# Reordering the drain of the software pipeline: the last tiles' transposes, residual, convolution and hi/lo splits on the tensor, vector and scalar engines

A Trainium2 kernel in raw Bass, reviewed for correctness before it was run.

## The reference

~~~python
import numpy as np
import jax
import jax.numpy as jnp
def _softmax(x, axis=-1):
    return jax.nn.softmax(x, axis=axis)
def _gelu(x):
    return jax.nn.gelu(x, approximate=True)
def _silu(x):
    return jax.nn.silu(x)
def _sigmoid(x):
    return jax.nn.sigmoid(x)
def _layernorm(x, axis=-1, eps=1e-05):
    m = jnp.mean(x, axis=axis, keepdims=True)
    v = jnp.var(x, axis=axis, keepdims=True)
    return (x - m) / jnp.sqrt(v + eps)
def _scatter_add(tgt, idx, src, axis=0):
    return tgt.at[idx].add(src)
def _segment_sum(src, seg, n):
    return jax.ops.segment_sum(src, seg, n)
kernel_name = 'mk_adaln_ffn_d2_seqx_r8_380e8b'
def setup_inputs(seed: int=0):
    np.random.seed(seed)
    _w = jnp.asarray
    def _rec_inputs():
        import jax
        import jax.numpy as jnp
        _rk = jax.random.key(seed)
        x = -0.000125 + 0.9999 * jax.random.normal(jax.random.fold_in(_rk, 1), (128, 32, 512), jnp.float32)
        _lenS = 32 - jax.random.randint(jax.random.fold_in(_rk, 7), (128,), 0, max(1, 32 // 4) + 1, jnp.int32)
        _lenS2 = 32 - jax.random.randint(jax.random.fold_in(_rk, 8), (128,), 0, max(1, 32 // 4) + 1, jnp.int32)
        cond_128 = 0.0061147 + 1.02565 * jax.random.normal(jax.random.fold_in(_rk, 11), (128, 128), jnp.float32)
        fside_S_0 = -0.022604 + 0.987366 * jax.random.normal(jax.random.fold_in(_rk, 12), (32,), jnp.float32)
        return (x, cond_128, fside_S_0)
    x, cond_128, fside_S_0 = _rec_inputs()
    def _L0_cond_setup():
        import jax, jax.numpy as jnp
        import numpy as np
        K = 8
        T = 1.0
        D_EMBD = 128
        IN_C = 32
        OUT_C = 32
        BS = 32
        H = 512
        HID = 128
        key = jax.random.key(seed)
        ks = jax.random.split(key, 10)
        s = lambda fan_in: 1.0 / np.sqrt(fan_in)
        return {'x': jax.random.normal(ks[0], (BS, IN_C, H), dtype=jnp.float32), 'embedding': jax.random.normal(ks[1], (BS, D_EMBD), dtype=jnp.float32), 'W0': jax.random.normal(ks[2], (D_EMBD, HID), dtype=jnp.float32) * s(D_EMBD), 'b0': jnp.zeros((HID,), dtype=jnp.float32), 'W1': jax.random.normal(ks[3], (HID, HID), dtype=jnp.float32) * s(HID), 'b1': jnp.zeros((HID,), dtype=jnp.float32), 'W2': jax.random.normal(ks[4], (HID, K), dtype=jnp.float32) * s(HID), 'b2': jnp.zeros((K,), dtype=jnp.float32), 'weight': jax.random.normal(ks[5], (K, OUT_C, IN_C, 1), dtype=jnp.float32) * s(IN_C), 'bias_k': jax.random.normal(ks[6], (K, OUT_C), dtype=jnp.float32) * 0.1}
    _L0_cond_all = _L0_cond_setup()
    _L0_cond_in = {k: v for k, v in _L0_cond_all.items() if k in ('W0', 'b0', 'W1', 'b1', 'W2', 'b2', 'weight', 'bias_k')}
    del _L0_cond_all
    def _L0_ffn_setup():
        import jax, jax.numpy as jnp
        import numpy as np
        SCALING = 16.0 / 8.0
        GAMMA = 1.0
        EPS = 1e-12
        key = jax.random.key(seed)
        ks = jax.random.split(key, 8)
        B, T, H, O = (4, 256, 512, 512)
        E_tot, E_act, r = (16, 4, 8)
        return {'x': jax.random.normal(ks[0], (B, T, H), jnp.float32), 'W_base': jax.random.normal(ks[1], (O, H), jnp.float32) * 0.02, 'b_base': jax.random.normal(ks[2], (O,), jnp.float32) * 0.02, 'lora_A': jax.random.normal(ks[3], (E_tot, r, H), jnp.float32) * 0.02, 'lora_B': jax.random.normal(ks[4], (E_tot, O, r), jnp.float32) * 0.02, 'router_W': jax.random.normal(ks[5], (E_tot, H), jnp.float32) * 0.02, 'router_b': jax.random.normal(ks[6], (E_tot,), jnp.float32) * 0.02, 'domain_prior': jax.random.uniform(ks[7], (E_tot,), jnp.float32), 'active': jnp.arange(E_act, dtype=jnp.int32)}
    _L0_ffn_all = _L0_ffn_setup()
    _L0_ffn_in = {k: v for k, v in _L0_ffn_all.items() if k in ('W_base', 'b_base', 'lora_A', 'lora_B', 'router_W', 'router_b', 'domain_prior', 'active')}
    del _L0_ffn_all
    def _L1_cond_setup():
        import jax, jax.numpy as jnp
        import numpy as np
        from jax import lax
        N, C_IN, L = (32, 32, 512)
        C_OUT, K, GROUPS = (32, 9, 4)
        C_DIM, PAD, STRIDE = (128, 4, 1)
        key = jax.random.key(seed)
        k1, k2, k3, k4, k5 = jax.random.split(key, 5)
        x = jax.random.normal(k1, (N, C_IN, L), dtype=jnp.float32)
        c = jax.random.normal(k2, (N, C_DIM), dtype=jnp.float32)
        weight = jax.random.normal(k3, (C_OUT, C_IN // GROUPS, K), dtype=jnp.float32)
        c_weight = jax.random.normal(k4, (C_OUT, C_DIM), dtype=jnp.float32)
        bias = jax.random.normal(k5, (C_OUT,), dtype=jnp.float32)
        return {'x': x, 'c': c, 'weight': weight, 'c_weight': c_weight, 'bias': bias}
    _L1_cond_all = _L1_cond_setup()
    _L1_cond_in = {k: v for k, v in _L1_cond_all.items() if k in ('weight', 'c_weight')}
    del _L1_cond_all
    def _L1_ffn_setup():
        import jax, jax.numpy as jnp
        import numpy as np
        N_EXPERTS = 28
        TOP_K = 2
        RANK = 8
        LORA_ALPHA = 16
        SCALING = LORA_ALPHA / RANK
        TEMP = 1.0
        key = jax.random.key(seed)
        ks = jax.random.split(key, 5)
        B, S, D_IN, D_OUT = (4, 256, 512, 512)
        x = jax.random.normal(ks[0], (B, S, D_IN), dtype=jnp.float32)
        base_W = jax.random.normal(ks[1], (D_OUT, D_IN), dtype=jnp.float32) * (1.0 / np.sqrt(D_IN))
        gate_W = jax.random.normal(ks[2], (N_EXPERTS, D_IN), dtype=jnp.float32) * (1.0 / np.sqrt(D_IN))
        lora_A = jax.random.normal(ks[3], (N_EXPERTS, RANK, D_IN), dtype=jnp.float32) * (1.0 / np.sqrt(D_IN))
        lora_B = jax.random.normal(ks[4], (N_EXPERTS, D_OUT, RANK), dtype=jnp.float32) * 0.01
        return {'x': x, 'base_W': base_W, 'gate_W': gate_W, 'lora_A': lora_A, 'lora_B': lora_B}
    _L1_ffn_all = _L1_ffn_setup()
    _L1_ffn_in = {k: v for k, v in _L1_ffn_all.items() if k in ('base_W', 'gate_W', 'lora_A', 'lora_B')}
    del _L1_ffn_all
    return {'x': x, 'cond_128': cond_128, 'fside_S_0': fside_S_0, 'L0_cond_W0': _L0_cond_in['W0'], 'L0_cond_b0': _L0_cond_in['b0'], 'L0_cond_W1': _L0_cond_in['W1'], 'L0_cond_b1': _L0_cond_in['b1'], 'L0_cond_W2': _L0_cond_in['W2'], 'L0_cond_b2': _L0_cond_in['b2'], 'L0_cond_weight': _L0_cond_in['weight'], 'L0_cond_bias_k': _L0_cond_in['bias_k'], 'L0_ffn_W_base': _L0_ffn_in['W_base'], 'L0_ffn_b_base': _L0_ffn_in['b_base'], 'L0_ffn_lora_A': _L0_ffn_in['lora_A'], 'L0_ffn_lora_B': _L0_ffn_in['lora_B'], 'L0_ffn_router_W': _L0_ffn_in['router_W'], 'L0_ffn_router_b': _L0_ffn_in['router_b'], 'L0_ffn_domain_prior': _L0_ffn_in['domain_prior'], 'L0_ffn_active': _L0_ffn_in['active'], 'L1_cond_weight': _L1_cond_in['weight'], 'L1_cond_c_weight': _L1_cond_in['c_weight'], 'L1_ffn_base_W': _L1_ffn_in['base_W'], 'L1_ffn_gate_W': _L1_ffn_in['gate_W'], 'L1_ffn_lora_A': _L1_ffn_in['lora_A'], 'L1_ffn_lora_B': _L1_ffn_in['lora_B']}
def reference(x, cond_128, fside_S_0, L0_cond_W0, L0_cond_b0, L0_cond_W1, L0_cond_b1, L0_cond_W2, L0_cond_b2, L0_cond_weight, L0_cond_bias_k, L0_ffn_W_base, L0_ffn_b_base, L0_ffn_lora_A, L0_ffn_lora_B, L0_ffn_router_W, L0_ffn_router_b, L0_ffn_domain_prior, L0_ffn_active, L1_cond_weight, L1_cond_c_weight, L1_ffn_base_W, L1_ffn_gate_W, L1_ffn_lora_A, L1_ffn_lora_B):
    import jax
    import jax.numpy as jnp
    def _L0_cond_ref(x, embedding, W0, b0, W1, b1, W2, b2, weight, bias_k):
        import jax, jax.numpy as jnp
        import numpy as np
        K = 8
        T = 1.0
        D_EMBD = 128
        IN_C = 32
        OUT_C = 32
        BS = 32
        H = 512
        HID = 128
        h = jax.nn.gelu(embedding @ W0 + b0, approximate=False)
        h = jax.nn.gelu(h @ W1 + b1, approximate=False)
        att = jax.nn.softmax((h @ W2 + b2) / T, axis=-1)
        agg_w = jnp.einsum('bk,koi->boi', att, weight[..., 0])
        agg_b = att @ bias_k
        out = jnp.einsum('boi,bih->boh', agg_w, x) + agg_b[:, :, None]
        return out
    def _L0_ffn_ref(x, W_base, b_base, lora_A, lora_B, router_W, router_b, domain_prior, active):
        import jax, jax.numpy as jnp
        import numpy as np
        SCALING = 16.0 / 8.0
        GAMMA = 1.0
        EPS = 1e-12
        y = jnp.einsum('bth,oh->bto', x, W_base) + b_base
        A = lora_A[active]
        Bm = lora_B[active]
        z = jnp.einsum('bth,erh->bter', x, A)
        contribs = jnp.einsum('bter,eor->bteo', z, Bm) * SCALING
        logits = jnp.einsum('bth,eh->bte', x, router_W) + router_b
        logits = logits[..., active]
        prior = domain_prior[active]
        alpha = jax.nn.softmax(jnp.log(prior + EPS) + logits / GAMMA, axis=-1)
        return y + jnp.einsum('bteo,bte->bto', contribs, alpha)
    def _L1_cond_ref(x, c, weight, c_weight, bias):
        import jax, jax.numpy as jnp
        import numpy as np
        from jax import lax
        N, C_IN, L = (32, 32, 512)
        C_OUT, K, GROUPS = (32, 9, 4)
        C_DIM, PAD, STRIDE = (128, 4, 1)
        out = lax.conv_general_dilated(x, weight, window_strides=(STRIDE,), padding=[(PAD, PAD)], dimension_numbers=('NCH', 'OIH', 'NCH'), feature_group_count=GROUPS)
        ctx = jnp.einsum('nd,od->no', c, c_weight)
        out = out + ctx[:, :, None] + bias[None, :, None]
        return out
    def _L1_ffn_ref(x, base_W, gate_W, lora_A, lora_B):
        import jax, jax.numpy as jnp
        import numpy as np
        N_EXPERTS = 28
        TOP_K = 2
        RANK = 8
        LORA_ALPHA = 16
        SCALING = LORA_ALPHA / RANK
        TEMP = 1.0
        B, S, D_in = x.shape
        xf = x.reshape(B * S, D_in)
        base = xf @ base_W.T
        logits = xf @ gate_W.T
        top_vals, top_idx = jax.lax.top_k(logits, TOP_K)
        top_probs = jax.nn.softmax(top_vals / TEMP, axis=-1)
        N = xf.shape[0]
        gate_full = jnp.zeros((N, N_EXPERTS), dtype=xf.dtype).at[jnp.arange(N)[:, None], top_idx].add(top_probs)
        h = jnp.einsum('nd,erd->ner', xf, lora_A)
        h = h * (gate_full * SCALING)[:, :, None]
        lora_out = jnp.einsum('ner,eor->no', h, lora_B)
        out = base + lora_out
        return out.reshape(B, S, -1)
    x = x + _L0_ffn_ref(_L0_cond_ref(x, cond_128, L0_cond_W0, L0_cond_b0, L0_cond_W1, L0_cond_b1, L0_cond_W2, L0_cond_b2, L0_cond_weight, L0_cond_bias_k), L0_ffn_W_base, L0_ffn_b_base, L0_ffn_lora_A, L0_ffn_lora_B, L0_ffn_router_W, L0_ffn_router_b, L0_ffn_domain_prior, L0_ffn_active)
    x = x + _L1_ffn_ref(_L1_cond_ref(x, cond_128, L1_cond_weight, L1_cond_c_weight, fside_S_0), L1_ffn_base_W, L1_ffn_gate_W, L1_ffn_lora_A, L1_ffn_lora_B)
    return x
_drawn_inputs = setup_inputs
def setup_inputs(seed=0):
    import zlib
    import numpy as np
    out = dict(_drawn_inputs(seed))
    spreads = {'L0_cond_b0': (0.0, 0.8), 'L0_cond_b1': (0.0, 0.8), 'L0_cond_b2': (0.0, 0.8)}
    factors = {'L0_cond_bias_k': 6.129,
     'L0_ffn_b_base': 4.616,
     'L0_ffn_lora_A': 7.996,
     'L0_ffn_lora_B': 7.983,
     'L0_ffn_router_W': 8.0,
     'L0_ffn_router_b': 8.0,
     'L0_ffn_domain_prior': 8.0}
    for name, (base, spread) in spreads.items():
        noise = np.random.default_rng([zlib.crc32(name.encode()), seed]).standard_normal(out[name].shape)
        drawn = base * np.exp(spread * noise) if base else spread * noise
        out[name] = jnp.asarray(drawn.astype(out[name].dtype))
    for name, factor in factors.items():
        out[name] = (out[name] * factor).astype(out[name].dtype)
    return out
~~~

## The kernel before

This version passed the check below.

Parts that the change does not touch are left out, as marked.

~~~python
import numpy as np
import concourse.bass as bass
from concourse import mybir
from contextlib import ExitStack
P = 128
BATCH, CH, D = 128, 32, 512
BT = P // CH
NT = BATCH // BT
HC = D // P
NPH, NQ = 4, D // 4
GROUPS, GC, TAPS = 4, 8, 9
CG = BT * GROUPS
WIN = 12
KIM = WIN * GC
NQP = NQ + 2
E0, ACT0, R = 16, 4, 8
L0N = ACT0 * R
ZS = R + 1
Z0N = ACT0 * ZS
E1 = 28
L1N = E1 * R
H1N = L1N + E1
HB = L1N // 2
K1 = HB + 1
K0 = 3 * L0N + 5
MK = 8
UA = 3
PHASED_OUT = True
SCALING = 2.0
EPS = 1e-12
UNROLL, LAG = 4, 2
C_COND, C_W0, C_W1, C_W2, C_B2, C_B0, C_B1, C_FS, C_CW = 0, 128, 256, 384, 392, 400, 401, 402, 403
C_END = C_CW + CH
class Tile:
# ... lines 35 to 38 left out
    def n(self):
        return self.c if self.i is None else self.i * UNROLL + self.c
    def mod(self, m):
        return self.c % m
    def over(self, m):
        return self.c // m if self.i is None else self.i * (UNROLL // m) + self.c // m
    def count(self, of=1, part=1):
        return self.c * of + part if self.i is None else self.i * (UNROLL * of) + (self.c * of + part)
    def live(self):
        return self.i is not None or 0 <= self.c < NT
def steps(engine, step, first, last, loop_from, loops):
    for c in range(first, loop_from):
# ... lines 51 to 56 left out
def build(nc, x, xt, pack, kw, rows_a, rows_b, router, active, b_base, w0, w1, a1, b1, wc, out):
    f32, f32r, i32, u32 = mybir.dt.float32, mybir.dt.float32r, mybir.dt.int32, mybir.dt.uint32
    ALU = mybir.AluOpType
    ACT = mybir.ActivationFunctionType
    X = mybir.AxisListType.X
    ctx = ExitStack()
    with ctx:
        def sb(name, shape, dt=f32):
            return ctx.enter_context(nc.sbuf_tensor(name, shape, dt))
        def pb(name, banks=1):
            return ctx.enter_context(nc.psum_tensor(name, [P, banks * 512], f32))
        def sem(name):
            return ctx.enter_context(nc.semaphore(name))
        scratch = nc.dram_tensor("x1_scratch", (NT, P, NPH, NQP), f32, kind="Internal").ap()
# ... lines 71 to 89 left out
        b1_lo = sb("b1_lo", [K1, 2, D], f32r)
        mix = sb("mix", [P, NT, P])
        mix_raw = sb("mix_raw", [P, CH // BT * BATCH])
        ident = sb("ident", [P, P])
# ... lines 94 to 108 left out
        att_t = sb("att_t", [MK, BATCH])
        beta0 = sb("beta0", [P, NT])
        beta1 = sb("beta1", [P, NT])
        beta5 = sb("beta5", [P, NT, 5])
        rs0 = sb("rs0", [P, Z0N])
        prior = sb("prior", [1, E0])
# ... lines 115 to 117 left out
        vrow = sb("vrow", [P, ACT0])
        z_add = sb("z_add", [P, NT, Z0N])
        rs1 = sb("rs1", [P, H1N])
        x_sb = sb("x_sb", [P, 4, D])
# ... lines 122 to 163 left out
        NY = D // 2
        ZA, ZB, ZE = 512 - Z0N - NY, 512, 512 + NY
        HALVES = {"a": (slice(ZA, ZB), slice(0, Z0N + NY)), "b": (slice(ZB, ZE), slice(Z0N + NY, Z0N + D))}
# ... lines 167 to 217 left out
        block = ctx.enter_context(nc.Block())
        def is_last(tile):
            return tile.i is None and tile.c == NT - 1
        def at(tile, c):
            return tile.i is None and tile.c == c
        def y1_bank(tile):
            return p_u[:, 0:512] if is_last(tile) else p_y1
        def after(eng, semaphore, tile, ahead=0, of=1, part=1):
            t = tile + ahead
            if t.live():
                eng.wait_ge(semaphore, t.count(of, part))
        def after_dma(eng, semaphores, tile, ahead=0, count=16):
            t = tile + ahead
            if t.live():
                m = len(semaphores)
                eng.wait_ge(semaphores[t.mod(m)], (t.over(m) + 1) * count)
        p_mlp, p_rs0, p_vrow = p_y0[:, 512:512 + P], p_y0[:, 640:640 + Z0N], p_y0[:, 680:680 + ACT0]
        p_am, p_att, p_beta0 = p_t[:, 0:MK], p_t[0:MK, P:2 * P], p_t[:, 2 * P:2 * P + NT]
        p_beta1, p_rsw0, p_rs1, p_rsw1 = p_cv[:, 0:NT], p_cv, p_cv[:, 0:H1N], p_cv[0:1, :]
        def by_phases(a):
            return a[:].rearrange("p (a r o) -> p a r o", r=NPH, o=GC)
        def by_group(a):
            return a.rearrange("p r (a o) -> p a r o", o=GC)
        def mix_blocks(tiles, n, b):
            rows = slice(b * CH, (b + 1) * CH)
            return (mix[rows, tiles, b * CH + n:(b + 1) * CH:BT],
                    p_mix[n * CH:(n + 1) * CH, :].rearrange("p (m t b) -> p t b m", b=BT, t=NT)[:, tiles, b])
        RAW = CH // BT * BATCH // 2
        def raw_blocks(n, b):
            rows = slice(b * CH, (b + 1) * CH)
            return (mix[rows, REST, b * CH + n:(b + 1) * CH:BT],
                    mix_raw[n * CH:(n + 1) * CH, :].rearrange("p (m t b) -> p t b m", b=BT, t=NT)[:, REST, b])
        def by_slot(z):
            return z.rearrange("p (s n) -> p s n", n=ZS)
        FIRST, REST = slice(0, UNROLL), slice(UNROLL, NT)
        W0_ORDER = (0, 2, 1, 3)
        MIX_FIRST, MIX_REST = BT * BT // 2, BT * BT
        @block.sync
        def _(sp):
# ... lines 257 to 291 left out
            def step(s):
# ... lines 293 to 310 left out
                if s.live():
                    after(sp, x1_done, s)
                    sp.dma_start(scratch[s.n()], x1[:, s.mod(4)]).then_inc(x1_stored[s.mod(4)], 16)
            steps(sp, step, 0, NT + 2, 3, 6)
            for n in range(2):
                sp.wait_ge(y_stored[n], 16 * NT // 2)
        @block.gpsimd
        def _(pool):
# ... lines 319 to 333 left out
            for f in range(2):
                pool.memset(x1[:, :, :, f * (NQP - 1):f * (NQP - 1) + 1], 0.0).then_inc(x1_padded, 1)
            for n in range(0, NT, UNROLL):
                pool.memset(mix[:, n:n + UNROLL, :], 0.0).then_inc(mix_zeroed, 1)
            pool.wait_ge(ld_act, 16)
# ... lines 339 to 348 left out
            def step(s):
                if s.live():
# ... lines 351 to 354 left out
                    if at(s, 0):
                        pool.wait_ge(raw_act_done, 1)
                        pool.wait_ge(raw_dve_done, 1)
                        pool.wait_ge(mix_zeroed, NT // UNROLL)
                    if at(s, 0) or at(s, 1):
                        pool.wait_ge(g0_beta_done, s.c + 1)
                    if at(s, 0) or at(s, 1):
                        for n in range(2 * s.c, 2 * s.c + 2):
                            for b in range(BT):
                                pool.tensor_copy(*raw_blocks(n, b)).then_inc(mix_rest_done, 1)
                                pool.wait_ge(mix_rest_done, n * BT + b + 1)
                if (s + -LAG).live():
# ... lines 367 to 370 left out
                    pool.tensor_copy(g1[:, 1, 0:1], beta1[:, bass.ds(v.n(), 1)]).then_inc(g1_beta_done, 1)
            steps(pool, step, 0, NT + 1, 3, 6)
        @block.scalar
        def _(act):
# ... lines 375 to 380 left out
            def mix_high(t):
                if t.i is None and t.c in (0, UNROLL):
                    if t.c == 0:
                        act.wait_ge(mix_act_done, MIX_FIRST)
                        act.wait_ge(mix_dve_done, MIX_FIRST)
                    else:
                        act.wait_ge(mix_rest_done, MIX_REST)
                after(act, mixed_mm, t, -4)
                nc.scalar.copy(mix_hi[:, t.mod(4)], mix[:, t.n(), :]).then_inc(mixt_hi_done, 1)
            def u_high(t, half):
                banks, cols = HALVES[half]
                after(act, u_mm[half], t)
                after(act, mixed_mm, t, -4)
                nc.scalar.copy(u_hi[:, t.mod(4), cols], p_u[:, banks]).then_inc(u_hi_done[half], 1)
            def mix_copies(tiles, ns):
                for n in ns:
                    for b in range(BT):
                        nc.scalar.copy(*mix_blocks(tiles, n, b)).then_inc(mix_act_done, 1)
            def w0_high(c):
                act.wait_ge(ld_w0[c], 16)
                nc.scalar.copy(w0_hi[:, c, Z0N:Z0N + D], w_sb[:, c]).then_inc(w0_hi_act, 1)
            act.wait_ge(eps_done, 1)
            nc.scalar.activation(prior_log[:], prior[:], ACT.Ln).then_inc(vlog_done, 1)
            act.wait_ge(u1_mm, 1)
            nc.scalar.activation(m1[:], p_mlp, ACT.Gelu, bias=pack_sb[:, C_B0:C_B0 + 1]).then_inc(m1_done, 1)
            act.wait_ge(u2_mm, 1)
            nc.scalar.activation(m2[:], p_mlp, ACT.Gelu, bias=pack_sb[:, C_B1:C_B1 + 1]).then_inc(m2_done, 1)
            act.wait_ge(am_max_done, 1)
            nc.scalar.activation(am_exp[:], am[:], ACT.Exp, bias=am_max[:], accum_out=am_sum[:]).then_inc(am_exp_done, 1)
            w0_high(1)
            w0_high(3)
            first, second, third = (Tile(None, t) for t in range(3))
            xt_high(second)
            act.wait_ge(a0_done, ACT0)
            nc.scalar.copy(w0_hi[:, :, 0:Z0N], a0[:]).then_inc(a0_hi_done, 1)
            u_high(first, "b")
            act.wait_ge(mix_zeroed, 1)
            act.wait_ge(mix_mm, 1)
            mix_copies(FIRST, range(BT // 2))
            u_high(first, "a")
            mix_high(first)
            xt_high(third)
            mix_high(second)
            nc.scalar.copy(mix_raw[:, 0:RAW], p_mix[:, 0:RAW]).then_inc(raw_act_done, 1)
            act.wait_ge(rsw0_mm, 1)
            nc.scalar.copy(b0_raw[3 * L0N:3 * L0N + 3], p_rsw0[3 * L0N:3 * L0N + 3]).then_inc(rsw0_done, 1)
            def step(s):
                if (s + -3).live():
                    after(act, g1_tr, s, -3)
                    nc.scalar.copy(g1t_hi[:], p_g1t).then_inc(g1t_hi_done, 1)
                def c1_high(v):
                    after(act, c1_tr, v)
                    after(act, y1_mm, v, -2)
                    nc.scalar.copy(by_group(c1_hi[:, v.mod(2)]), by_phases(c1)).then_inc(c1_hi_done, 1)
                def z0_exponent(v):
                    after(act, z0_nmax_done, v)
                    nc.scalar.activation(z0_exp[:], by_slot(z0[:])[:, :, R], ACT.Exp, bias=z0_nmax[:],
                                         accum_out=z0_sum[:]).then_inc(z0_exp_done, 1)
                if (s + -LAG).live() and not is_last(s + -LAG):
                    c1_high(s + -LAG)
                if is_last(s + -1):
                    c1_high(s + -1)
                if s.live() and not is_last(s):
                    z0_exponent(s)
                early = at(s, 0) or at(s, 1)
                if at(s, 0):
                    act.wait_ge(rsw0_done, 1)
                    act.wait_ge(ld_rows_b, 16 * ACT0)
                    act.wait_ge(copied_b, 16 * 4)
                    nc.scalar.copy(b0_round[:], b0_raw[:]).then_inc(b0_round_done, 1)
                if not early and (s + 2).live():
                    mix_high(s + 2)
                if not early and (s + 4).live():
                    xt_high(s + 4)
                t = s + (s.c + 1 if early else UA)
                if t.live():
                    u_high(t, "b")
                if at(s, 1):
                    u_high(t, "a")
                if s.live():
                    after(act, g0_tr, s)
                    nc.scalar.copy(g0t[:], p_g0t).then_inc(g0t_done, 1)
                if (s + -LAG).live():
                    after(act, ntop_done, s, -LAG)
                    nc.scalar.activation(t_exp[:], top[:, 0:2], ACT.Exp, bias=ntop[:],
                                         accum_out=t_sum[:]).then_inc(t_exp_done, 1)
                if at(s, NT - 2):
                    z0_exponent(s + 1)
                if t.live() and not at(s, 1):
                    u_high(t, "a")
                if at(s, 0):
                    xt_high(s + 3)
                    act.wait_ge(mix_zeroed, NT // UNROLL)
                    u_high(t + 1, "b")
                    act.wait_ge(ld_a1, 16)
                    nc.scalar.copy(a1_hi[:], a1_sb[:]).then_inc(a1_hi_done, 1)
                    mix_high(s + 2)
                    u_high(t + 1, "a")
                if at(s, 1):
                    xt_high(s + 3)
                    mix_high(s + 2)
                    act.wait_ge(ld_w1, 16)
                    nc.scalar.copy(w1_hi[:, 0:HC // 2], w_sb[:, 0:HC // 2]).then_inc(w1_hi_done, 1)
                    u_high(t + 1, "b")
                    nc.scalar.copy(w1_hi[:, HC // 2:HC], w_sb[:, HC // 2:HC]).then_inc(w1_hi_done, 1)
                    u_high(t + 1, "a")
                    xt_high(s + 4)
                if at(s, 2):
                    act.wait_ge(rsw1_mm, 1)
                    act.wait_ge(ld_b1, 32)
                    nc.scalar.copy(b1_sb[0:1, 1, :], p_rsw1).then_inc(rsw1_done, 1)
                    act.wait_ge(rsw1_done, 1)
                    nc.scalar.copy(b1_hi[:], b1_sb[:]).then_inc(b1_hi_done, 1)
            steps(act, step, 0, NT + 2, 3, 6)
        @block.vector
        def _(dve):
            V = nc.vector
            V.memset(ones[:], 1.0).then_inc(ones_done, 1)
            dve.wait_ge(ones_done, 1)
            V.tensor_copy(ones_r[:], ones[:]).then_inc(ones_r_done, 1)
            V.memset(beta5[:, :, 3:5], 1.0).then_inc(beta5_ones, 1)
            dve.wait_ge(ld_rt, 16)
            V.tensor_scalar(prior[:], rt_sb[:, 1], EPS, None, ALU.add).then_inc(eps_done, 1)
            def xt_low(t):
                after(dve, xt_hi_done, t)
                V.tensor_tensor(xt_lo[:, t.mod(2)], xt_sb[:, t.mod(4)], xt_hi[:, t.mod(2)].bitcast(f32),
                                ALU.subtract).then_inc(xt_lo_done, 1)
            first, second, third = (Tile(None, t) for t in range(3))
            def mix_low(t):
                after(dve, mixt_hi_done, t)
                V.tensor_tensor(mix_lo[:, t.mod(4)], mix[:, t.n(), :], mix_hi[:, t.mod(4)].bitcast(f32),
                                ALU.subtract).then_inc(mixt_lo_done, 1)
            def w0_high(c, n):
                dve.wait_ge(ld_w0[c], 16)
                V.tensor_copy(w0_hi[:, c, Z0N:Z0N + D], w_sb[:, c]).then_inc(w0_hi_dve, 1)
                dve.wait_ge(w0_hi_dve, n)
            def w0_low(c):
                V.tensor_tensor(w0_lo[:, c, Z0N:Z0N + D], w_sb[:, c], w0_hi[:, c, Z0N:Z0N + D].bitcast(f32),
                                ALU.subtract).then_inc(w0_lo_done, 1)
            def u_low(t, half):
# ... lines 521 to 592 left out
            def step(s):
                def output(v):
                    after(dve, y1_mm, v)
                    after_dma(dve, y_stored, v, -2)
                    V.tensor_tensor(y_sb[:, v.mod(2), :].rearrange("p (f q) -> p f q", f=NPH),
                                    y1_bank(v).rearrange("p (f q) -> p f q", f=NPH), x1[:, v.mod(4), :, 1:1 + NQ],
                                    ALU.add).then_inc(y_done, 1)
                def residual(v):
                    after(dve, y0_mm, v)
                    after_dma(dve, x_loaded, v)
                    after_dma(dve, x1_stored, v, -4)
                    V.tensor_tensor(x1[:, v.mod(4), :, 1:1 + NQ], p_x1.rearrange("p (f q) -> p f q", q=NQ),
                                    x_sb[:, v.mod(4), :].rearrange("p (f q) -> p f q", f=NPH), ALU.add).then_inc(x1_done, 1)
                def c1_transposed(v):
                    after(dve, cv_mm, v)
                    after(dve, c1_hi_done, v, -1)
                    after(dve, c1_lo_done, v, -1)
                    V.transpose(c1[:], p_cv).then_inc(c1_tr, 1)
                def c1_low(v):
                    after(dve, c1_hi_done, v)
                    V.tensor_tensor(by_group(c1_lo[:, v.mod(2)]), by_phases(c1),
# ... lines 614 to 624 left out
                def g0_scaled(v):
                    after(dve, z0_exp_done, v)
                    V.reciprocal(z0_rec[:], z0_sum[:]).then_inc(z0_rec_done, 1)
                    after(dve, z0_rec_done, v)
                    V.tensor_scalar(alpha[:], z0_exp[:], z0_rec[:], SCALING, ALU.mult, ALU.mult).then_inc(alpha_done, 1)
                    after(dve, alpha_done, v)
                    V.tensor_tensor(g0[:].rearrange("p (s r) -> p s r", r=R), by_slot(z0[:])[:, :, 0:R],
                                    alpha[:].unsqueeze(2).to_broadcast([P, ACT0, R]), ALU.mult).then_inc(g0_done, 1)
                    after(dve, g0_done, v)
                    after(dve, g0_tr, v, -1)
                    V.tensor_copy(g0s[:, 0:3 * L0N].rearrange("p (a n) -> p a n", n=L0N)[:, 0:3:2, :],
                                  g0[:].unsqueeze(1).to_broadcast([P, 2, L0N])).then_inc(g0_hi_done, 1)
                    after(dve, g0_hi_done, v)
                    V.tensor_tensor(g0s[:, L0N:2 * L0N], g0[:], g0s[:, 0:L0N].bitcast(f32), ALU.subtract).then_inc(g0_lo_done, 1)
                ahead = at(s, NT - 2) or is_last(s)
                if (s + -LAG).live() and not is_last(s + -LAG):
                    c1_transposed(s + -LAG)
                if (s + -3).live() and not is_last(s + -LAG):
                    g1t_low(s + -3)
                if s.live() and not is_last(s):
                    z0_logits(s)
                if (s + -LAG).live() and not is_last(s + -LAG):
                    c1_low(s + -LAG)
                if s.live() and not is_last(s):
                    g0_scaled(s)
                if at(s, 0):
                    dve.wait_ge(b0_round_done, 1)
                    dve.wait_ge(lomask_done, 1)
                    V.scalar_tensor_tensor(b0_stack[:], b0_round[:].bitcast(f32), minus_lo_row[0:K0], b0_raw[:],
                                           ALU.mult, ALU.add).then_inc(b0_done, 1)
                    u_low(s + 1, "b")
                    u_low(s + 1, "a")
                    residual(s)
                    xt_low(s + 3)
                    u_low(s + 2, "b")
                    dve.wait_ge(a1_hi_done, 1)
                    V.tensor_tensor(a1_lo[:], a1_sb[:], a1_hi[:].bitcast(f32), ALU.subtract).then_inc(a1_lo_done, 1)
                    u_low(s + 2, "a")
                if at(s, 1):
                    u_low(s + 2, "b")
                    u_low(s + 2, "a")
                    mix_low(s + 1)
                    residual(s)
                    xt_low(s + 3)
                    dve.wait_ge(rs1_mm, 1)
                    V.tensor_copy(rs1[:], p_rs1).then_inc(rs1_done, 1)
                    u_low(s + 3, "b")
                    for n in range(2):
                        half = slice(n * HC // 2, (n + 1) * HC // 2)
                        dve.wait_ge(w1_hi_done, n + 1)
                        V.tensor_tensor(w1_lo[:, half], w_sb[:, half], w1_hi[:, half].bitcast(f32),
                                        ALU.subtract).then_inc(w1_lo_done, 1)
                        if n == 0:
                            u_low(s + 3, "a")
                    xt_low(s + 4)
                    mix_low(s + 2)
                if (s + -3).live() and not is_last(s + -LAG):
                    output(s + -3)
                if ahead:
                    residual(s)
                if is_last(s + -1):
                    c1_transposed(s + -1)
                    c1_low(s + -1)
                early = at(s, 0) or at(s, 1)
                if not early and (s + 4).live():
                    xt_low(s + 4)
                if not early and (s + 2).live():
                    mix_low(s + 2)
                if (s + -LAG).live():
                    v = s + -LAG
                    if at(v, 0):
                        dve.wait_ge(rs1_done, 1)
                        dve.wait_ge(beta1_done, 1)
                        dve.wait_ge(iota_e_done, 1)
                    after(dve, h1_mm, v)
                    beta = beta1[:, bass.ds(v.n(), 1)]
                    V.scalar_tensor_tensor(h1[:, L1N:H1N], rs1[:, L1N:H1N], beta, p_h1[:, L1N:H1N],
                                           ALU.mult, ALU.add).then_inc(logits_done, 1)
                    after(dve, logits_done, v)
                    V.scalar_tensor_tensor(h1[:, 0:L1N], rs1[:, 0:L1N], beta, p_h1[:, 0:L1N],
                                           ALU.mult, ALU.add).then_inc(h1_done, 1)
                    V.max(top[:], h1[:, L1N:H1N]).then_inc(top_done, 1)
                    after(dve, top_done, v)
                    V.tensor_scalar(ntop[:], top[:, 0:1], -1.0, None, ALU.mult).then_inc(ntop_done, 1)
                    V.max_index(top_i[:], top[:], h1[:, L1N:H1N]).then_inc(top_i_done, 1)
                    after(dve, top_i_done, v)
                    V.tensor_copy(top_f[:], top_i[:, 0:2]).then_inc(top_f_done, 1)
                    if is_last(v):
                        g1t_low(s + -3)
                    after(dve, t_exp_done, v)
                    V.reciprocal(t_rec[:], t_sum[:]).then_inc(t_rec_done, 1)
                    after(dve, t_rec_done, v)
                    V.tensor_scalar(prob[:], t_exp[:], t_rec[:], SCALING, ALU.mult, ALU.mult).then_inc(prob_done, 1)
                    after(dve, prob_done, v)
                    after(dve, top_f_done, v)
                    V.tensor_scalar(gate_a[:], iota_e[:], top_f[:, 0:1], prob[:, 0:1], ALU.is_equal, ALU.mult).then_inc(gate_a_done, 1)
                    V.tensor_scalar(gate_b[:], iota_e[:], top_f[:, 1:2], prob[:, 1:2], ALU.is_equal, ALU.mult).then_inc(gate_b_done, 1)
                    after(dve, gate_a_done, v)
                    after(dve, gate_b_done, v)
                    V.tensor_tensor(gate[:], gate_a[:], gate_b[:], ALU.add).then_inc(gate_done, 1)
                    after(dve, gate_done, v)
                    after(dve, h1_done, v)
                    after(dve, g1_tr, v, -1)
                    V.tensor_tensor(g1[:, :, 1:K1].rearrange("p a (e r) -> p a e r", r=R),
                                    h1[:, 0:L1N].rearrange("p (a e r) -> p a e r", a=2, r=R),
                                    gate[:].rearrange("p (a e) -> p a e", a=2).unsqueeze(3).to_broadcast([P, 2, E1 // 2, R]),
                                    ALU.mult).then_inc(g1_done, 1)
                if is_last(s + -LAG):
                    output(s + -3)
                if at(s, NT - 2):
                    z0_logits(s + 1)
                    g0_scaled(s + 1)
                if not early and (s + UA).live():
                    u_low(s + UA, "b")
                    u_low(s + UA, "a")
                if not early and not ahead and s.live():
                    residual(s)
                if at(s, 2):
                    dve.wait_ge(b1_hi_done, 1)
                    V.tensor_tensor(b1_lo[:], b1_sb[:], b1_hi[:].bitcast(f32), ALU.subtract).then_inc(b1_lo_done, 1)
                    z_rows(REST, 2)
                    dve.wait_ge(z_add_done, 2)
            dve.wait_ge(x1_padded, 2)
            steps(dve, step, 0, NT + 2, 3, 6)
        @block.tensor
        def _(pe):
            mm = nc.tensor.matmul
            def hi_passes(psum, operands, start):
                for n, (lhs_hi, _, rhs_hi, rhs_lo) in enumerate(operands):
                    mm(psum, lhs_hi, rhs_hi, start=start and n == 0, stop=False)
                    mm(psum, lhs_hi, rhs_lo, start=False, stop=False)
            def lo_passes(psum, operands, stop):
                for n, (_, lhs_lo, rhs_hi, _) in enumerate(operands):
                    last = mm(psum, lhs_lo, rhs_hi, start=False, stop=stop and n == len(operands) - 1)
                return last
            def column_sums(psum, rows, hi, lo):
                for c in range(HC):
                    mm(psum, ones_r[:, 0:rows], hi[:, c], start=c == 0, stop=False)
                    last = mm(psum, ones_r[:, 0:rows], lo[:, c], start=False, stop=c == HC - 1)
                return last
            def u_operands(t, cols):
                slot = t.mod(2)
                return [(xt_hi[:, slot, c * P:(c + 1) * P], xt_lo[:, slot, c * P:(c + 1) * P], w0_hi[:, c, cols], w0_lo[:, c, cols])
                        for c in range(HC)]
            def u_half(t, half):
                banks, cols = HALVES[half]
                after(pe, xt_hi_done, t)
                after(pe, u_lo_done[half], t, -1)
                hi_passes(p_u[:, banks], u_operands(t, cols), True)
                after(pe, xt_lo_done, t)
                lo_passes(p_u[:, banks], u_operands(t, cols), True).then_inc(u_mm[half], 1)
            pe.wait_ge(ones_done, 1)
            for _ in range(5):
                mm(p_u[:, 0:P], ones[:], ones[:], start=True, stop=True)
            pe.wait_ge(ld_pack, 16)
            cond = pack_sb[:, C_COND:C_COND + BATCH]
            mm(p_mlp, pack_sb[:, C_W0:C_W0 + P], cond, start=True, stop=True).then_inc(u1_mm, 1)
            by_batch = [slice(b * CH, (b + 1) * CH) for b in range(BT)]
            for b in range(BT):
                last = mm(p_beta1[by_batch[b]], pack_sb[:, C_CW:C_CW + CH],
                          cond.rearrange("p (t b) -> p b t", b=BT)[:, b, :], start=True, stop=True)
# ... lines 786 to 824 left out
            def step(s):
                def mixing(v):
                    slot = v.mod(4)
                    if at(v, 0):
# ... lines 829 to 834 left out
                    for half in "ab":
                        banks, cols = HALVES[half]
                        ops = [(mix_hi[:, slot], mix_lo[:, slot], u_hi[:, slot, cols], u_lo[:, slot, cols])]
                        hi_passes(p_y0[:, banks], ops, True)
                        lo_passes(p_y0[:, banks], ops, half == "a").then_inc(z0_mm if half == "a" else mixed_mm, 1)
                def transpose_g0(v):
                    after(pe, g0_lo_done, v)
# ... lines 842 to 845 left out
                    mm(p_g0t, g0s[:], ident_r[:], start=True, stop=True).then_inc(g0_tr, 1)
                def low_rank_0(v):
                    after(pe, g0t_done, v)
                    if at(v, 0):
                        pe.wait_ge(b0_done, 1)
                    mm(p_y0[:, ZA + Z0N:ZB], g0t[:], b0_stack[:, 0:NY], start=False, stop=True, skip_group_check=True)
                    mm(p_y0[:, ZB:ZE], g0t[:], b0_stack[:, NY:D], start=False, stop=True).then_inc(y0_mm, 1)
                def conv(v):
                    after_dma(pe, win_loaded, v, 0, 16 * (WIN // NPH))
                    after(pe, c1_tr, v, -1)
# ... lines 856 to 861 left out
                    for g in range(GROUPS):
                        for j in range(P // CH):
                            rows = slice(j * CH, (j + 1) * CH)
                            last = mm(p_cv[rows, :].rearrange("p (b g m) -> p b g m", b=BT, g=GROUPS)[:, :, g], wc_sb[:, g, :],
                                      win[:, v.mod(2)].rearrange("p (b g) q -> p b g q", g=GROUPS)[:, :, g, rows],
                                      start=True, stop=True)
                    last.then_inc(cv_mm, 1)
                def transpose_g1(v):
                    after(pe, g1_done, v)
                    after(pe, g1_beta_done, v)
                    after(pe, g1t_lo_done, v, -1)
                    if at(v, 0):
                        pe.wait_ge(g1_padded, 1)
                    for a in range(2):
                        last = nc.tensor.transpose(p_g1t[:, a, :], g1[:, a, :], ident[:])
                    last.then_inc(g1_tr, 1)
                def low_rank_1(v):
                    ranks = [(g1t_hi[:, a, :], g1t_lo[:, a, :], b1_hi[:, a, :], b1_lo[:, a, :]) for a in range(2)]
                    after(pe, g1t_hi_done, v)
                    hi_passes(y1_bank(v), ranks, False)
                    after(pe, g1t_lo_done, v)
                    lo_passes(y1_bank(v), ranks, True).then_inc(y1_mm, 1)
                def lows_1(v):
                    lows = [(c1_hi[:, v.mod(2), c, :], c1_lo[:, v.mod(2), c, :], a1_hi[:, c, :], a1_lo[:, c, :]) for c in range(HC)]
                    after(pe, c1_hi_done, v)
                    after(pe, h1_done, v, -1)
                    if at(v, 0):
                        pe.wait_ge(a1_lo_done, 1)
                        pe.wait_ge(mix_act_done, MIX_FIRST)
                        pe.wait_ge(mix_dve_done, MIX_FIRST)
                        pe.wait_ge(raw_act_done, 1)
                        pe.wait_ge(raw_dve_done, 1)
                    hi_passes(p_h1[:, 0:H1N], lows, True)
                    after(pe, c1_lo_done, v)
                    lo_passes(p_h1[:, 0:H1N], lows, True).then_inc(h1_mm, 1)
                def base_1(v, between=lambda: None):
                    full = [(c1_hi[:, v.mod(2), c, :], c1_lo[:, v.mod(2), c, :], w1_hi[:, c, :], w1_lo[:, c, :]) for c in range(HC)]
                    if at(v, 0):
                        pe.wait_ge(w1_lo_done, 2)
                    elif not is_last(v):
                        after(pe, y_done, v, -1)
                    hi_passes(y1_bank(v), full, True)
                    between()
                    lo_passes(y1_bank(v), full, False)
                if at(s, NT - 3):
                    mixing(s)
                    low_rank_1(s + -3)
                    lows_1(s + -LAG)
                    transpose_g0(s)
                    base_1(s + -LAG, lambda: low_rank_0(s))
                    conv(s + -1)
                    mixing(s + 1)
                    transpose_g1(s + -LAG)
                elif at(s, NT - 2) or is_last(s):
                    low_rank_1(s + -3)
                    transpose_g0(s)
                    lows_1(s + -LAG)
                    low_rank_0(s)
                    if is_last(s):
                        base_1(s + -LAG)
                    else:
                        base_1(s + -LAG, lambda: mixing(s + 1))
                    conv(s + -1)
                    transpose_g1(s + -LAG)
                elif is_last(s + -1):
                    low_rank_1(s + -3)
                    conv(s + -1)
                    lows_1(s + -LAG)
                    base_1(s + -LAG)
                    lows_1(s + -1)
                    transpose_g1(s + -LAG)
                elif is_last(s + -LAG):
                    base_1(s + -LAG, lambda: low_rank_1(s + -3))
                    transpose_g1(s + -LAG)
                    low_rank_1(s + -LAG)
                else:
                    if s.live():
                        mixing(s)
                    if (s + -3).live():
                        low_rank_1(s + -3)
                    if (s + -LAG).live() and not at(s, 2):
                        lows_1(s + -LAG)
                    early = at(s, 0) or at(s, 1)
                    t = s + (s.c + 1 if early else UA)
                    if t.live():
                        u_half(t, "b")
                        if at(s, 1):
                            u_half(t, "a")
                        transpose_g0(s)
                        if at(s, 1):
                            pe.wait_ge(a1_lo_done, 1)
                            pe.wait_ge(rsw0_done, 1)
                            column_sums(p_rs1, P, a1_hi, a1_lo).then_inc(rs1_mm, 1)
                        else:
                            u_half(t, "a")
                        low_rank_0(s)
                        if early:
                            u_half(t + 1, "b")
                            u_half(t + 1, "a")
                    if at(s, 2):
                        lows_1(s + -LAG)
                        pe.wait_ge(w1_lo_done, 2)
                        after(pe, c1_tr, s, -2)
                        column_sums(p_rsw1, 1, w1_hi, w1_lo).then_inc(rsw1_mm, 1)
                    if (s + -LAG).live():
                        base_1(s + -LAG)
                    if (s + -1).live():
                        conv(s + -1)
                    if (s + -LAG).live():
                        transpose_g1(s + -LAG)
                if at(s, 2):
                    pe.wait_ge(b1_lo_done, 1)
            steps(pe, step, 0, NT + 1, 3, 6)
def by_phase(a):
    return np.ascontiguousarray(a.reshape(*a.shape[:-1], NQ, NPH).swapaxes(-1, -2)).reshape(a.shape)
def lay_out(i):
    f = np.float32
    pack = np.zeros((P, C_END), f)
    pack[:, C_COND:C_COND + BATCH] = i["cond_128"].T
    pack[:, C_W0:C_W0 + P] = i["L0_cond_W0"]
    pack[:, C_W1:C_W1 + P] = i["L0_cond_W1"]
# ... lines 983 to 986 left out
    pack[:, C_FS] = np.tile(i["fside_S_0"], BT)
# ... lines 988 to 1004 left out
    c = np.ascontiguousarray
    rows = i["x"].reshape(NT, P, HC, P)
    return {
        "x": by_phase(i["x"]), "xt": c(rows.transpose(0, 3, 2, 1)).reshape(NT, P, HC * P), "pack": pack, "kw": c(kw),
        "rows_a": c(rows_a), "rows_b": c(rows_b),
        "router": c(router), "active": c(i["L0_ffn_active"][None, :]),
# ... lines 1011 to 1013 left out
def kernel(**inputs):
# ... lines 1015 to 1018 left out
    args = {n: nc.dram_tensor(f"in_{n}", a.shape, mybir.dt.from_np(a.dtype), kind="ExternalInput").ap()
            for n, a in arrays.items()}
    out = nc.dram_tensor("out", (BATCH, CH, D), mybir.dt.float32, kind="ExternalOutput").ap()
# ... lines 1022 to 1026 left out
~~~

## The change

The change shortens the tail of a hand-scheduled pipeline over 32 tiles by moving work that is ready early ahead of work that still waits. In step 31 the tensor engine transposes the last tile's gated layer-0 activations first and finishes its low-rank product before the layer-1 logits, and the vector engine forms the last residual before the output of tile 28. In step 32 the logits of tile 30 go ahead of the last convolution. The transpose and hi/lo split of tile 31's convolution are tucked into gaps of tile 30's top-2 gating.

~~~diff
--- before.py
+++ after.py
@@ -437,10 +437,8 @@
                     nc.scalar.activation(z0_exp[:], by_slot(z0[:])[:, :, R], ACT.Exp, bias=z0_nmax[:],
                                          accum_out=z0_sum[:]).then_inc(z0_exp_done, 1)
                 if (s + -LAG).live() and not is_last(s + -LAG):
                     c1_high(s + -LAG)
-                if is_last(s + -1):
-                    c1_high(s + -1)
                 if s.live() and not is_last(s):
                     z0_exponent(s)
                 early = at(s, 0) or at(s, 1)
                 if at(s, 0):
@@ -463,8 +461,10 @@
                 if (s + -LAG).live():
                     after(act, ntop_done, s, -LAG)
                     nc.scalar.activation(t_exp[:], top[:, 0:2], ACT.Exp, bias=ntop[:],
                                          accum_out=t_sum[:]).then_inc(t_exp_done, 1)
+                if is_last(s + -1):
+                    c1_high(s + -1)
                 if at(s, NT - 2):
                     z0_exponent(s + 1)
                 if t.live() and not at(s, 1):
                     u_high(t, "a")
@@ -677,15 +677,14 @@
                         if n == 0:
                             u_low(s + 3, "a")
                     xt_low(s + 4)
                     mix_low(s + 2)
+                if is_last(s):
+                    residual(s)
                 if (s + -3).live() and not is_last(s + -LAG):
                     output(s + -3)
-                if ahead:
+                if at(s, NT - 2):
                     residual(s)
-                if is_last(s + -1):
-                    c1_transposed(s + -1)
-                    c1_low(s + -1)
                 early = at(s, 0) or at(s, 1)
                 if not early and (s + 4).live():
                     xt_low(s + 4)
                 if not early and (s + 2).live():
@@ -708,8 +707,10 @@
                     V.tensor_scalar(ntop[:], top[:, 0:1], -1.0, None, ALU.mult).then_inc(ntop_done, 1)
                     V.max_index(top_i[:], top[:], h1[:, L1N:H1N]).then_inc(top_i_done, 1)
                     after(dve, top_i_done, v)
                     V.tensor_copy(top_f[:], top_i[:, 0:2]).then_inc(top_f_done, 1)
+                    if is_last(v + 1):
+                        c1_transposed(v + 1)
                     if is_last(v):
                         g1t_low(s + -3)
                     after(dve, t_exp_done, v)
                     V.reciprocal(t_rec[:], t_sum[:]).then_inc(t_rec_done, 1)
@@ -728,8 +729,10 @@
                     V.tensor_tensor(g1[:, :, 1:K1].rearrange("p a (e r) -> p a e r", r=R),
                                     h1[:, 0:L1N].rearrange("p (a e r) -> p a e r", a=2, r=R),
                                     gate[:].rearrange("p (a e) -> p a e", a=2).unsqueeze(3).to_broadcast([P, 2, E1 // 2, R]),
                                     ALU.mult).then_inc(g1_done, 1)
+                    if is_last(v + 1):
+                        c1_low(v + 1)
                 if is_last(s + -LAG):
                     output(s + -3)
                 if at(s, NT - 2):
                     z0_logits(s + 1)
@@ -911,23 +914,28 @@
                     base_1(s + -LAG, lambda: low_rank_0(s))
                     conv(s + -1)
                     mixing(s + 1)
                     transpose_g1(s + -LAG)
-                elif at(s, NT - 2) or is_last(s):
+                elif at(s, NT - 2):
                     low_rank_1(s + -3)
                     transpose_g0(s)
                     lows_1(s + -LAG)
                     low_rank_0(s)
-                    if is_last(s):
-                        base_1(s + -LAG)
-                    else:
-                        base_1(s + -LAG, lambda: mixing(s + 1))
+                    base_1(s + -LAG, lambda: mixing(s + 1))
+                    conv(s + -1)
+                    transpose_g1(s + -LAG)
+                elif is_last(s):
+                    transpose_g0(s)
+                    low_rank_1(s + -3)
+                    low_rank_0(s)
+                    lows_1(s + -LAG)
+                    base_1(s + -LAG)
                     conv(s + -1)
                     transpose_g1(s + -LAG)
                 elif is_last(s + -1):
                     low_rank_1(s + -3)
+                    lows_1(s + -LAG)
                     conv(s + -1)
-                    lows_1(s + -LAG)
                     base_1(s + -LAG)
                     lows_1(s + -1)
                     transpose_g1(s + -LAG)
                 elif is_last(s + -LAG):
~~~

## The check

The check is the build for the chip, then a run in the instruction-level simulator with its race detector on. The run must end, and the outputs must be finite and agree with the reference within bounds. The ways it can end:

A. it passes
B. a data race: two accesses to the same memory (SBUF, PSUM or DRAM) that nothing orders, a PSUM bank conflict among them
C. a semaphore race: a wait that different increments can meet, or an increment or clear that is not ordered with a wait and can change what the wait sees
D. deadlock or hang: instructions wait on each other for ever, whether the build finds the cycle, the simulator stops, or the run times out
E. NaN or inf turns up in an output or on the way
F. wrong values: finite, but they differ from the reference by more than the check allows
G. a read of memory that was never written or still holds another tile's data, or an access out of bounds
H. the build refuses the kernel: no space, an operand or instruction that the hardware rules do not allow, or a check of the builder such as low-precision accumulation
I. the chip stops the program with an error

## The review, before the run

Numbers: NT = 32, LAG = 2, and the tail runs outside the hardware loop. The changed steps are s = 31 (`is_last(s)`) and s = 32 (`is_last(s + -1)`).

**Deadlock, s = 32.**
- PE order is now low_rank_1(29), lows_1(30), conv(31), base_1(30), lows_1(31), transpose_g1(30).
- DVE runs the top-2 work of tile 30 up to `top_f`, then c1_transposed(31), which waits for `cv_mm` of 31. PE reaches conv(31) after lows_1(30), whose inputs c1_hi/c1_lo(30) come earlier on ACT and DVE.
- ACT does t_exp(30), then c1_high(31). DVE issues `ntop` before c1_transposed(31), and c1_transposed(31) before it waits on `t_exp_done`.
- c1_low(31) follows g1(30), which needs only `g1_tr` of 29, from step 31. lows_1(31) waits for c1_low(31) ahead of transpose_g1(30), and nothing before c1_low(31) needs `g1_tr` of 30. No cycle.

**Deadlock, s = 31.** DVE's residual(31) waits for `y0_mm` of 31. PE reaches it after low_rank_1(28), whose g1t_low(28) comes earlier on DVE. g0t(31) on ACT follows c1_high(29), fed by conv(29) from step 30. No cycle.

**Buffers.**
- `c1` has one copy. c1_transposed(31) still waits for `c1_hi_done` and `c1_lo_done` of 30. Safe.
- `c1_hi/c1_lo[:, 1]`: c1_high waits for `y1_mm` of 29, so base_1(29) has finished reading. Safe.
- `x1[:, 3]`: output(27) read it. base_1(28) waits for `y_done` of 27 and precedes `y0_mm` of 31 on PE. `x1_stored` of 27 is waited for. Safe.
- `p_cv`: conv(31) waits for `c1_tr` of 30. Safe.
- `p_h1`: lows_1(31) waits for `h1_done` of 30. Safe.

**Counts.** Each moved instruction still runs once, on the same engine, in the same tile order for its semaphore. `is_last(v + 1)` holds only for v = 30, and the loop's tiles have `i` set.

**Least trusted: the bank of the two transposes.**
- PSUM has eight banks. `p_u` and `p_y0` take two each; `p_y1`, `p_h1`, `p_cv` and `p_t` take one each.
- `p_g1t` (256 columns) cannot safely share with `p_h1`: transpose_g1(30) follows lows_1(31) while DVE may be reading `p_h1`, and that passed before. `p_y0` is read by residual and `p_u` by the u splits at conflicting moments. `p_cv` is full.
- `p_g0t` (128 columns) meets similar objections, so both very likely sit in `p_t`, whose setup views are also cut in steps of P. K0 = 101 and K1 = 113 rows reach all four quadrants.
- Every old branch ran `low_rank_1(s + -3)` before `transpose_g0(s)`. Its waits on `g1t_hi_done` and `g1t_lo_done` kept PE out of the bank while ACT and DVE read `p_g1t`.
- Step 31 now starts with `transpose_g0(s)`. Its visible wait, `after(pe, g0_lo_done, v)`, is met by g0_scaled(31), which DVE runs at the end of step 30.
- ACT's `nc.scalar.copy(g1t_hi[:], p_g1t)` for tile 28 and DVE's g1t_low(28) belong to step 31. PE's write to the bank is therefore unordered with both reads.
- ACT's copy of `p_g0t` for 31 is also unordered with DVE's read of `p_g1t` for 28. c1_high(29) on ACT only proves c1_transposed(29), which DVE runs before g1t_low(28).
- The Trainium skill's PSUM page says two engines in one bank and quadrant collide even at disjoint columns, reads against reads included.
- Four lines of transpose_g0 are not shown. A wait on `g1t_lo_done` of v − 3 there would close this. transpose_g1 is shown whole and has no such guard for `p_g0t`; it relies on PE order, so a guard here is less likely than not.

**Numerics and layouts.** Operands, start/stop flags and accumulation groups are unchanged. The `start=True` of transpose_g0 clears bits in its bank but not the data of `p_g1t`.

Chances: A 0.35, B 0.56, C 0.01, D 0.03, E 0.01, F 0.01, G 0.01, H 0.01, I 0.01.

Forecast: B

## The result

The version failed with a data race.

~~~text
PsumBankConflict: PSUM bank conflict (core 0): PE WRITE(p_t) and the earlier DVE READ(p_t) both use PSUM bank 7, partitions 0-31, and nothing orders them: the earlier instruction is DVE instruction #892 and engine PE is only synchronized with DVE instructions through #890. Two engines may not access one 2048-byte PSUM bank within the same 32-partition quadrant at the same time, reads included and whether or not their bytes overlap (here partitions 0-112 on DVE and 0-100 on PE): the bank is one single-ported RAM per partition and the hardware does not arbitrate. On trn2 the NEFF runs to completion and NRT reports TRAINIUM_NC_ERROR_TYPE_PSUM_COLLISION (NRT_EXEC_COMPLETED_WITH_ERR, code 1004), a colliding read can return corrupted data and a colliding Activation or DVE write is mostly dropped; measured for every pairing of a PE write, an Activation read or write and a DVE read or write in one block, clean across quadrants and across banks. Order the two with a semaphore wait, or put them on different banks. (neuron-cc's scheduler fences such pairs, in a pass concourse does not run; Tile serializes the accesses to each PSUM bank.)
Prior Instruction I-1884 : DVE TensorTensor wait:S[g1t_hi_done]>=29 out=[dt.float32r@g1t_lo_set:[[256, 113], [1, 256]]] in=[dt.float32@p_t_set:[[512, 113], [1, 256]], dt.float32@g1t_hi_set:[[256, 113], [1, 256]]] op=AluOpType.subtract  update:S[g1t_lo_done]++1
Current Instruction I-3213 :  PE Matmult wait:S[g0_beta_done]>=32 out=[dt.float32@p_t_set+256:[[512, 101], [1, 128]]] in=[dt.float32r@ident_r_set:[[128, 128], [1, 128]], dt.float32r@g0s_set:[[101, 128], [1, 101]]] start_tensor_calc=True stop_tensor_calc=True tile_size=(128, 128) tile_position=(0, 0)  update:S[g0_tr]++1
~~~

## The repair

A later version passed the same check. Against the failing version:

~~~diff
--- before.py
+++ after.py
@@ -872,23 +872,24 @@
                 def transpose_g1(v):
                     after(pe, g1_done, v)
                     after(pe, g1_beta_done, v)
                     after(pe, g1t_lo_done, v, -1)
                     if at(v, 0):
                         pe.wait_ge(g1_padded, 1)
                     for a in range(2):
                         last = nc.tensor.transpose(p_g1t[:, a, :], g1[:, a, :], ident[:])
                     last.then_inc(g1_tr, 1)
-                def low_rank_1(v):
+                def low_rank_1(v, between=lambda: None):
                     ranks = [(g1t_hi[:, a, :], g1t_lo[:, a, :], b1_hi[:, a, :], b1_lo[:, a, :]) for a in range(2)]
                     after(pe, g1t_hi_done, v)
                     hi_passes(y1_bank(v), ranks, False)
                     after(pe, g1t_lo_done, v)
+                    between()
                     lo_passes(y1_bank(v), ranks, True).then_inc(y1_mm, 1)
                 def lows_1(v):
                     lows = [(c1_hi[:, v.mod(2), c, :], c1_lo[:, v.mod(2), c, :], a1_hi[:, c, :], a1_lo[:, c, :]) for c in range(HC)]
                     after(pe, c1_hi_done, v)
                     after(pe, h1_done, v, -1)
                     if at(v, 0):
                         pe.wait_ge(a1_lo_done, 1)
                         pe.wait_ge(mix_act_done, MIX_FIRST)
                         pe.wait_ge(mix_dve_done, MIX_FIRST)
@@ -918,20 +919,19 @@
                 elif at(s, NT - 2):
                     low_rank_1(s + -3)
                     transpose_g0(s)
                     lows_1(s + -LAG)
                     low_rank_0(s)
                     base_1(s + -LAG, lambda: mixing(s + 1))
                     conv(s + -1)
                     transpose_g1(s + -LAG)
                 elif is_last(s):
-                    transpose_g0(s)
-                    low_rank_1(s + -3)
+                    low_rank_1(s + -3, lambda: transpose_g0(s))
                     low_rank_0(s)
                     lows_1(s + -LAG)
                     base_1(s + -LAG)
                     conv(s + -1)
                     transpose_g1(s + -LAG)
                 elif is_last(s + -1):
                     low_rank_1(s + -3)
                     lows_1(s + -LAG)
                     conv(s + -1)
~~~

## Which parts matter

Each of these was run through the same check:

- only the part of the repair at lines 881 to 881 (from `def low_rank_1(v):`) of the failing version: failed with a data race, as before
- the repair without its part at lines 886 to 886 (from `lo_passes(y1_bank(v), ranks, True).then_inc(y1_mm, 1)`) of the failing version: deadlocked ("DeadlockException: Deadlock detected! / simulate(): machine quiescent with 15 timeline(s) still parked — deadlock: /   core 0 I-1023: parked on SemWait { wait: SyncWait { sync_type: semaphore, id: 223, ant_name: Some("g0_tr"), wait_mode: sem_ge_imm, wait_value: Some(32), wait_reg: None }, receive_overhead_ns: 8 }")
- the repair without its part at lines 927 to 928 (from `transpose_g0(s)`) of the failing version: failed with a data race, as before

## Why

**The fault.** The change opens PE's `elif is_last(s):` branch with

`transpose_g0(s)`
`low_rank_1(s + -3)`

in place of the old order, which ran `low_rank_1` first. NT is 128 // 4 = 32, so this is step 31. It transposes `g0` of tile 31 and runs the low-rank product of tile 28.

**The two instructions.** `count()` gives c + 1. The prior instruction waits for `g1t_hi_done` >= 29 and increments `g1t_lo_done`, so it is `g1t_low` of tile 28. DVE calls it in step 31 as `g1t_low(s + -3)`. The current instruction waits for `g0_beta_done` >= 32 and increments `g0_tr`, so it is `mm(p_g0t, g0s[:], ident_r[:], start=True, stop=True)` for tile 31.

The message places `p_g1t` at columns 0 to 255 of `p_t` and `p_g0t` at columns 256 to 383, both in bank 7. They cover K1 = 113 and K0 = 101 partitions. The bytes do not overlap, but the bank and the quadrants do.

**What PE knew.** The visible wait in front of the transpose is `after(pe, g0_lo_done, v)`. DVE meets it in `g0_scaled(s + 1)` at the end of step 30. In step 31 DVE then issues the transpose of `c1_transposed` for tile 29, and after it `g1t_low` for tile 28. This fits the message: PE synchronized through #890 while the read is #892. The match of #890 to the last instruction of `g0_scaled` is a reading of the code.

Nothing in front of the matmul waits for `g1t_lo_done` of tile 28. That wait sat inside `low_rank_1`, as `after(pe, g1t_lo_done, v)`. When `low_rank_1` came first, PE's program order carried its protection over to `transpose_g0`.

**The repair.** `low_rank_1` gains a `between` hook, called straight after `after(pe, g1t_lo_done, v)`. Step 31 passes `transpose_g0(s)` as that hook. The write to bank 7 now follows PE's wait for DVE's read. DVE's read itself waited for `g1t_hi_done`, so ACT's copy of `p_g1t` is also finished. This is a cure: a real wait now orders the pair. The hi passes still run before the transpose, on `p_y1`, which is in a separate PSUM bank.

**What the part runs decide.**
- The new signature alone leaves the call order as it was, and the race stays.
- The repair without its change at lines 927 to 928 also keeps `transpose_g0(s)` first, and the race stays.
- The repair without the `between()` call deadlocks. In code order, ACT's step 31 reaches `after(act, g0_tr, s)` ahead of its copy into `g0t`. PE's step 31 runs `low_rank_1` and then `low_rank_0`, which waits for `g0t_done`. The lambda is passed but never called, so the 32nd increment of `g0_tr` is never issued. The wait for 32 cannot be met, and by the code PE then stalls on `g0t_done`.

So within this repair the call and the moved transpose are both needed. The signature only makes the call possible; leaving it out alone was not run.

**What has nothing to do with it.** The passing version keeps the moved `c1_high`, `c1_transposed`, `c1_low` and `residual`. It also keeps `low_rank_0` ahead of `lows_1` in step 31, and `lows_1` ahead of `conv` in step 32.

**Not settled.** The message names one pair. By the visible code, ACT's copies of `p_g1t` for tile 28 and of `p_g0t` for tile 31 were also unordered with another engine. No run shows this, and some lines of `transpose_g0` and of gpsimd's step are left out. Restoring `low_rank_1(s + -3)` in full before `transpose_g0(s)` would by reading also cure it (not run).

## On a chip

It can do harm on a chip. The Trainium skill's PSUM page says that a TensorE write meeting a VectorE read in one bank and quadrant raises `PSUM_COLLISION`, that the run then ends with status 1004, and that the read may return wrong data even at disjoint columns. Here that read feeds `g1t_lo`; whether the two really overlap in time on a chip depends on timing and was not run.

## The review in hindsight

The review chose the right letter and named the right pair: PE's write of `p_g0t` for tile 31 against DVE's `g1t_low` of tile 28.

The step that decided it was to ask what the old order had been protecting: "Every old branch ran `low_rank_1(s + -3)` before `transpose_g0(s)`." It then placed the only visible wait, on `g0_lo_done`, at the end of DVE's step 30, ahead of the step 31 read. The tool's #890 and #892 fit that.

The shared bank had to be inferred by elimination because the allocation lines are left out, and the message confirms it. The two ACT pairs that the review adds were neither confirmed nor refuted by the run. No real flaw in the deciding argument.

## What to carry to other kernels

When a hand-scheduled kernel moves one call ahead of another on the same engine, list the semaphore waits inside the call that was overtaken, because the moved call may have relied on them through program order alone. Group PSUM views by bank and 32-partition quadrant, since disjoint columns do not make two engines safe. Place the moved instruction after every wait it needs, and check that a callback that carries it is really called: a dropped call removes its semaphore increment, and an engine that waits for that increment then hangs.
